# A change to a kernel

A Trainium2 kernel in raw Bass. Each change is traced through the code before it is run; then its result is given, and at the end why.

## The inputs

The reference program's inputs, by name, type and shape:

~~~text
x: float32 [2048, 64]
adj: int32 [2048, 2048]
L0_gnn_Qw: float32 [64, 512]
L0_gnn_Qb: float32 [512]
L0_gnn_Kw: float32 [64, 512]
L0_gnn_Kb: float32 [512]
L0_gnn_Vw: float32 [64, 512]
L0_gnn_Vb: float32 [512]
L0_gnn_a: float32 [8, 1024, 8]
L0_gnn_Pw: float32 [512, 64]
L0_gnn_Pb: float32 [64]
L1_gnn_w_k: float32 [64, 8]
L1_gnn_w_q: float32 [64, 8]
L2_gnn_W: float32 [64, 64]
L2_gnn_a: float32 [128, 1]
~~~

## The kernel

This version passes the check below. Parts that the changes do not touch are left out, as marked.

~~~python
import math
from contextlib import ExitStack
import concourse.bass as bass
from concourse import mybir
P = 128
ALU = mybir.AluOpType
ACT = mybir.ActivationFunctionType
AX = mybir.AxisListType
F32 = mybir.dt.float32
BF16 = mybir.dt.bfloat16
U8 = mybir.dt.uint8
I32 = mybir.dt.int32
LN_EPS = 1e-5
NORM_EPS = 1e-12
BALL_EPS = 1e-7
# ... lines 16 to 19 left out
def gnn_stack(nc, x_d, adj_d, Qw, Qb, Kw, Kb, Vw, Vb, a_rel, Pw, Pb, w_k, w_q, W2, a2, out_d):
    N, D = x_d.shape
    NT = N // P
# ... lines 23 to 27 left out
    HALF = 512
    TW = 2 * HALF
    NB = N // TW
    PARTS = 3
    DA = D + 1
    DX = D + 2
    RING = 16
    BLOCKS = N // HALF
# ... lines 36 to 39 left out
    BLKS = 4
    NINE = PARTS * PARTS
    STAGED = 16
    TB = HALF // P
# ... lines 44 to 48 left out
    with ctx:
# ... lines 50 to 56 left out
        work = sb("work", [P, NT, D])
        ident = sb("ident", [P, P])
# ... lines 59 to 61 left out
        stat = sb("stat", [P, 8, NT])
        small = sb("small", [P, 64])
# ... lines 64 to 73 left out
        at = [0]
        def part(n, shape=None):
            v = big[:, at[0]:at[0] + n]
            at[0] += n
            return v
# ... lines 79 to 100 left out
        at[0] = 0
        wload = part(3 * DM).rearrange("p (w n) -> p w n", w=3)[0:DA, :, :]
        wv = outT[0:DA, 2, 2 * HALF:2 * HALF + DM]
        slot_l, slot_r = [outT[:, 2, 2 * HALF + DM + n * NT * SW // 2:2 * HALF + DM + (n + 1) * NT * SW // 2].bitcast(BF16)
                          .rearrange("p (t r) -> p t r", r=SW) for n in range(2)]
        wide_l, wide_r = [outT[:, 1, n * N // 2:(n + 1) * N // 2].bitcast(BF16).rearrange("p (t g r) -> p t g r", t=NT, r=SW)
                          for n in range(2)]
        wT = part(3 * DC * DA).rearrange("p (w c n) -> p w c n", w=3, c=DC)
        pw = part(DC * D).rearrange("p (c n) -> p c n", c=DC)
        assert at[0] <= H // 2 * N
# ... lines 111 to 114 left out
        at[0] = H // 2 * N
        w2ring = part(W2R * N).rearrange("p (r n) -> p r n", r=W2R)
        assert at[0] <= NT * N
        adj_r = ring.rearrange("p r n -> p (r n)").bitcast(BF16).rearrange("p (r n) -> p r n", n=N)
        ADJ_HOME = [adj_r[:, r, :] for r in range(FIRST)] + [outT[:, 3, r * N // 2:(r + 1) * N // 2].bitcast(BF16) for r in range(2)] + \
            [vrow[:, 1, r * N // 2:(r + 1) * N // 2].bitcast(BF16) for r in range(2)] + \
            [work[:, :, :].rearrange("p t d -> p (t d)").bitcast(BF16),
             h[:, :, :].rearrange("p t d -> p (t d)")[:, 0:N // 2].bitcast(BF16)]
# ... lines 123 to 129 left out
        spare = [vrow[:, n // 2, n % 2 * TW:(n % 2 + 1) * TW] for n in range(4)]
        sq1, sq2, yr = [spare[n].rearrange("p (t d) -> p t d", t=NT) for n in range(3)]
        cent = arel[0:D, :, :, :].rearrange("p r c h -> p (r c h)")
        GROUPS = slice(0, NT - TB), slice(NT - TB, NT)
        y_mean, y_prod = small[:, 24:24 + NT], small[:, 8:8 + NT]
# ... lines 135 to 139 left out
        wflat = work[:, :, :].rearrange("p t d -> p (t d)")
        yflat = y[:, :, :].rearrange("p t d -> p (t d)")
        hT2 = hT[:, 0:N // 2]
# ... lines 143 to 146 left out
        k_slot = hT[:, N // 2:N // 2 + NT * E2 // 4].bitcast(BF16).rearrange("p (t e) -> p t e", t=NT // 2)
        yT = hT
        v2 = y[:, :, :]
        den_t = y[:, :, :].rearrange("p t d -> p (t d)").rearrange("p (b n) -> p b n", b=2)
        Y = [y[:, :, :], h[:, :, 0:D], y[:, :, :], h[:, :, 0:D]]
        APPS = len(Y)
        at[0] = 0
        lhs3 = part(N)
        rden = part(N)
        rdis = part(N)
        NW = 8
        wA = part(NW * HALF).rearrange("p (r n) -> p r n", r=NW)
        wB = part(NW * HALF).rearrange("p (r n) -> p r n", r=NW)
        wC = part(NW * HALF).rearrange("p (r n) -> p r n", r=NW)
        wD = part(NW * HALF).rearrange("p (r n) -> p r n", r=NW)
# ... lines 162 to 169 stand in the diff
        split_d = nc.dram_tensor("split_scratch", [NQ, PARTS, N], BF16, kind="Internal").ap()
        m_d = nc.dram_tensor("max_scratch", [H, N], F32, kind="Internal").ap()
        den_d = nc.dram_tensor("den_scratch", [H * BLOCKS, 4, HALF], F32, kind="Internal").ap()
        rden_d = nc.dram_tensor("rden_scratch", [H * BLOCKS, HALF], F32, kind="Internal").ap()
        names = """x_in w_in a_in l12_in staged0 staged1 vrow_in0 vrow_in1 vrow2 rows_out out_done ids ids2
            ones dve_chain adj_turned adj_copied ln_var ln_std h_ready h_turned hT_ready
            w_turned w_copied wa_done wall_ready s_done mx_done mx_read mxrow mxb tab_in tab_ready split_ready
            split_turned split_copied m_turned m_copied m_out vw_done vw_ready vp_done vp_read vals_done vals_read slots_built slots_turned slots_in v_scaled
# ... lines 178 to 186 stand in the diff
        staged = [s["staged0"], s["staged1"]]
        vrow_in = [s["vrow_in0"], s["vrow_in1"]]
        rrow_in = [s["rrow_in0"], s["rrow_in1"]]
        def bc(v, n=D):
            return v.unsqueeze(2).to_broadcast([P, NT, n])
        TILES0 = H * PER_HEAD
        BY_ROW = H * BLOCKS - 2
        UNITS = TILES0 // 4 * 3
# ... lines 195 to 212 left out
        def _(sp):
            sp.dma_start(x[:, :, :], x_d.rearrange("(t p) d -> p t d", p=P)).then_inc(s["x_in"], 16)
            for n, (w, b) in enumerate(((Qw, Qb), (Kw, Kb), (Vw, Vb))):
                sp.dma_start(wload[0:D, n, :], w).then_inc(s["w_in"], 16)
                sp.dma_start(wload[D:DA, n, :], b.rearrange("(o n) -> o n", o=1)).then_inc(s["w_in"], 16)
# ... lines 218 to 231 left out
            def stage_row(head):
                sp.dma_start(vrow[:, head % 2, :], m_d[head:head + 1, :].to_broadcast([P, N])).then_inc(vrow_in[head % 2], 16)
            def stage_rows(head, q):
                b, g, w = head % 2, q // 2, q % 2
                r0 = 32 * g + NINE * w
                sp.dma_start(op_l[r0:r0 + NINE, b, :],
                             split_d[(2 + w) * H + head, :, :].unsqueeze(1).to_broadcast([PARTS, PARTS, N]))\
                    .then_inc(staged[b], 16)
                sp.dma_start(op_r[r0:r0 + NINE, b, :],
                             split_d[w * H + head, :, :].unsqueeze(0).to_broadcast([PARTS, PARTS, N]))\
                    .then_inc(staged[b], 16)
            def stage_slot(n, c):
                head, q = (n + BLOCKS + 1) // BLOCKS, (n + 1) % BLOCKS * 3 + c
                if 2 <= head < H:
                    if q == 0:
                        stage_row(head)
                    elif q < 9:
# ... lines 249 to 275 left out
            sp.wait_ge(s["out_done"], 16)
        PROLOGUE = [("w", 0), ("fold", 0), ("hT", 0), ("vw", 0), ("s", 0), ("adj", 0), ("adj", 1), ("max", 0), ("adj", 2),
                    ("max", 1), ("value", 0), ("adj", 3), ("value", 1), ("adj", 4), ("tab", 0), ("value", 2), ("adj", 5),
                    ("value", 3), ("adj", 6), ("adj", 7), ("split", 0), ("slots", 0)]
        TILES1 = [(2 * jp + w, b) for jp in range(NT // 2) for b in range(NB) for w in range(2)]
        n1 = len(TILES1)
        def diagonal(jt):
            return (jt, jt // TB, jt % TB, TB)
# ... lines 284 to 295 stand in the diff
            for jt, c, b0, b1 in TILES3[k]:
                yield at * P, jt, c, b0 * P, (b1 - b0) * P
                at += b1 - b0
        def mirrors(k):
            for at, jt, c, i0, width in pieces(k):
                skip = P if c == jt // TB else 0
                if width > skip:
                    yield at + skip, jt, c * TB + (i0 + skip) // P, (width - skip) // P
        FINAL = {}
        for k in range(n3):
            for n, (at, jt, c, i0, width) in enumerate(pieces(k)):
                FINAL[c] = (k, 0, n)
            for n, (at, jt, ib, blocks) in enumerate(mirrors(k)):
                FINAL[jt // TB] = (k, 1, n)
        LAG_T, LAG_M, LAG_S = 4, 5, 6
# ... lines 311 to 313 left out
        def _(pool):
            pool.memset(ident[:, :], 0.0).then_inc(s["ids"], 1)
            pool.memset(identb[:, :], 0.0).then_inc(s["ids"], 1)
            pool.wait_ge(s["ids"], 2)
            for m in (ident, identb):
# ... lines 319 to 337 left out
            def normalise(n):
# ... lines 339 to 341 left out
                dst = accT[:, i0:i0 + HALF] if n < BLOCKS else blk[:, n % BLKS, :]
                pool.tensor_tensor(dst, blk[:, n % BLKS, :], rrow[:, n % 2, :], ALU.mult).then_inc(s["normed"], 1)
# ... lines 344 to 364 left out
            pool.tensor_tensor(h[:, :, 0:D], yr, bc(y_mean), ALU.subtract).then_inc(s["h_copied"], 1)
# ... lines 366 to 368 left out
            pool.tensor_tensor(h[:, :, 0:D], h[:, :, 0:D], bc(stat[:, 2, :]), ALU.mult).then_inc(s["h_copied"], 1)
# ... lines 370 to 374 left out
                                     k_part[:, c, w, :, :, 0:E]).then_inc(s["k_slots"], 1)
            pool.tensor_tensor(x[:, :, :], work[:, :, :], bc(stat[:, 7, :]), ALU.add).then_inc(s["x_back"], 1)
            for k in range(n3 + 1):
                if k < n3:
                    u = k % NW
                    pool.wait_ge(s["logs"], 2 * k + 2)
                    pool.tensor_tensor(wB[:, u, :], wB[:, u, :], wA[:, u, :], ALU.subtract).then_inc(s["ratio"], 1)
                if k >= 1:
# ... lines 383 to 395 stand in the diff
            def link(ins):
                chain[0] += 1
                ins.then_inc(s["dve_chain"], 1)
                dve.wait_ge(s["dve_chain"], chain[0])
            def ts(out, in_, s1, s2, o0, o1=None):
                if o1 is None:
                    return dve.tensor_scalar(out, in_, s1, None, o0)
                return dve.tensor_scalar(out, in_, s1, s2, o0, o1)
            def tt(out, a, b, op):
                return dve.tensor_tensor(out, a, b, op)
            roots = [0]
            def root(dst, var, of=slice(0, NT)):
                ts(stat[:, 4, of], var, 1.0, None, ALU.mult).then_inc(s["ln_var"], 1)
                roots[0] += 1
                dve.wait_ge(s["ln_std"], roots[0])
                link(dve.reciprocal(stat[:, 6, of], stat[:, 5, of]))
                link(tt(stat[:, 6, of], stat[:, 6, of], var, ALU.mult))
                link(tt(stat[:, 6, of], stat[:, 6, of], stat[:, 5, of], ALU.add))
                link(ts(stat[:, 6, of], stat[:, 6, of], 0.5, None, ALU.mult))
                link(dve.reciprocal(dst, stat[:, 6, of]))
            def center(v):
                link(dve.reduce_sum(stat[:, 0, :], v, AX.X))
                link(dve.scalar_tensor_tensor(work[:, :, :], bc(stat[:, 0, :]), -1.0 / D, v, ALU.mult, ALU.add))
            def sum_squares(dst, v, scratch):
                link(tt(scratch, v, v, ALU.mult))
                link(dve.reduce_sum(dst, scratch, AX.X))
            def layer_norm_of(of, signal):
                n = of.stop - of.start
                link(dve.reduce_sum(stat[:, 0, of], x[:, of, :], AX.X))
                link(dve.scalar_tensor_tensor(work[:, of, :], stat[:, 0, of].unsqueeze(2).to_broadcast([P, n, D]), -1.0 / D,
                                              x[:, of, :], ALU.mult, ALU.add))
                link(tt(h[:, of, 0:D], work[:, of, :], work[:, of, :], ALU.mult))
                link(dve.reduce_sum(stat[:, 1, of], h[:, of, 0:D], AX.X))
                link(ts(stat[:, 1, of], stat[:, 1, of], 1.0 / D, LN_EPS, ALU.mult, ALU.add))
                root(stat[:, 2, of], stat[:, 1, of], of)
                dve.scalar_tensor_tensor(h[:, of, 0:D], work[:, of, :], 0.0,
                                         stat[:, 2, of].unsqueeze(2).to_broadcast([P, n, D]), ALU.max, ALU.mult)\
                    .then_inc(s[signal], 1)
            def layer_norm(signal=None):
                center(x[:, :, :])
                sum_squares(stat[:, 1, :], work[:, :, :], h[:, :, 0:D])
                link(ts(stat[:, 1, :], stat[:, 1, :], 1.0 / D, LN_EPS, ALU.mult, ALU.add))
                root(stat[:, 2, :], stat[:, 1, :])
                r = dve.scalar_tensor_tensor(h[:, :, 0:D], work[:, :, :], 0.0, bc(stat[:, 2, :]), ALU.max, ALU.mult)
# ... lines 440 to 443 left out
            def split3(src, rem, dst):
                link(dve.tensor_copy(dst[:, :, 0, :], src))
                link(tt(rem, src, dst[:, :, 0, :], ALU.subtract))
                link(dve.tensor_copy(dst[:, :, 1, :], rem))
                link(tt(rem, rem, dst[:, :, 1, :], ALU.subtract))
                dve.tensor_copy(dst[:, :, 2, :], rem).then_inc(s["split_ready"], 1)
            def copy_h(n, rows):
                dve.wait_ge(s["h_turned"], n)
                dve.tensor_copy(hT[0:rows, 0:N // 2], ps[0:rows, 0:2, :].rearrange("p b n -> p (b n)"))\
                    .then_inc(s["hT_ready"], 1)
            dve.memset(h[:, :, D:DA], 1.0)
            dve.wait_ge(s["x_in"], 16)
            layer_norm("h_ready")
            copy_h(1, DA)
            dve.wait_ge(s["wa_done"], 1)
            dve.tensor_copy(wall[:, :], ps[0:DA, 7, 0:NQ]).then_inc(s["wall_ready"], 1)
            dve.wait_ge(s["vw_done"], 1)
            for w in range(2):
                r = dve.tensor_copy(wv.rearrange("p (c w d) -> p w c d", w=2, d=D)[:, w, :, :],
                                    ps[0:DA, 5 + w, 0:DC * D].rearrange("p (c d) -> p c d", d=D))
# ... lines 464 to 467 left out
            dve.reduce_max(small[:, 0:RH], s_nat[:, RH:2 * RH, :], AX.X).then_inc(s["mx_done"], 1)
            dve.wait_ge(s["mx_read"], 1)
            link(dve.reduce_max(small[0:RH, 20:21], ps[0:RH, 7, 0:P], AX.X))
            ts(small[0:RH, 24:24 + RH], ident[0:RH, 0:RH], small[0:RH, 20:21], None, ALU.mult).then_inc(s["mxrow"], 1)
# ... lines 472 to 485 left out
            ts(etab[:, 3 * RH:3 * RH + H, :], m_nat[:, 0:H, :], ROW_CAP, None, ALU.min).then_inc(s["tab_in"], 1)
# ... lines 487 to 500 left out
            for dst, src in ((wide_l, slot_l), (wide_r, slot_r)):
                dve.tensor_copy(dst, src.unsqueeze(2).to_broadcast([P, NT, P // SW, SW])).then_inc(s["slots_built"], 1)
# ... lines 503 to 515 left out
            def reciprocal_row(n):
# ... lines 517 to 519 left out
                dve.reciprocal(rden0[:, b, :], rden0[:, 2 + b, :]).then_inc(s["rden_ready"], 1)
# ... lines 521 to 533 left out
            dve.reduce_sum(fold2[:, DA:DX], ident[:, 0:P:32], AX.X).then_inc(s["fold_ready"], 1)
# ... lines 535 to 559 left out
            def add_rows(n):
# ... lines 561 to 571 left out
                ts(yr[:, of, :], work[:, of, :], 0.0, None, ALU.max).then_inc(s["relu_ready"], 1)
# ... lines 573 to 586 left out
            ts(y_mean, stat[:, 0, :], 1.0 / D, None, ALU.mult).then_inc(s["means"], 1)
# ... lines 588 to 598 left out
            dve.tensor_copy(w2c[:, D:DX], ps[0:D, 5, 5 * D:5 * D + 2]).then_inc(s["wall_ready"], 1)
# ... lines 600 to 616 left out
            dve.reduce_max(small[:, 0:2], stat[:, 0:2, :].rearrange("p a t -> p (a t)").rearrange("p (t w) -> p w t", w=2),
                           AX.X).then_inc(s["mx_done"], 1)
            dve.wait_ge(s["big_ready"], 1)
            link(dve.reduce_max(small[0:1, 2:4], ps[0:1, 6, 0:2 * P].rearrange("p (w n) -> p w n", w=2), AX.X))
            tt(small[0:1, 4:5], small[0:1, 2:3], small[0:1, 3:4], ALU.mult).then_inc(s["big_b"], 1)
# ... lines 622 to 624 left out
            dve.tensor_copy(kT[0:E2, 0:TW], psb[0:E2, 2, :]).then_inc(s["kq_ready"], 1)
            dve.wait_ge(s["big_s"], 1)
            ts(small[:, 6:7], ps[:, 6, 2 * P:2 * P + 1], -1.0, None, ALU.mult).then_inc(s["big_bias"], 1)
            for k in range(n1):
# ... lines 629 to 631 left out
                tt(e, e, mask[:, jt, b * TW:(b + 1) * TW], ALU.mult).then_inc(s["e_masked"], 1)
# ... lines 633 to 655 left out
            for c in range(BLOCKS):
                of = slice(c * TB, (c + 1) * TB)
                take_y(APPS - 1, c)
                dve.wait_ge(s["y_ready"], (APPS - 1) * BLOCKS + c + 1)
# ... lines 660 to 664 left out
            dve.reduce_max(small[:, 0:1], s2v[:, 1, :], AX.X).then_inc(s["mx_done"], 1)
            dve.wait_ge(s["mx_read"], 2)
            dve.reduce_max(small[0:1, 20:21], ps[0:1, 4, 3 * P:4 * P], AX.X).then_inc(s["mxrow"], 1)
# ... lines 668 to 671 left out
            ts(tab2[:, 2, :], s2v[:, 1, :], SLOPE, None, ALU.mult).then_inc(s["tab_in"], 1)
            dve.wait_ge(s["tab_ready"], 2)
            tt(v2.rearrange("p (b t) d -> p b t d", b=BLOCKS), wh[:, :, :, 0:D],
               tab2[:, 2, :].rearrange("p (b t) -> p b t", b=BLOCKS).unsqueeze(3).to_broadcast([P, BLOCKS, TB, D]), ALU.mult)\
                .then_inc(s["wh_ready"], 1)
            def join_halves(c):
                dve.wait_ge(s["half2_out"], c + 1)
                dve.tensor_tensor(out2T[0:D, c * HALF:(c + 1) * HALF], ps[0:D, c, :], half2[0:D, c, :], ALU.add)\
                    .then_inc(s["acc2_out"], 1)
            for b in range(NB):
                dve.wait_ge(s["vrow2"], 2 * b + 2)
                for jt in range(NT):
                    if jt >= W2R:
                        dve.wait_ge(s["denned2"], b * NT // 2 + (jt - W2R) // 4 * 2 + 2)
# ... lines 686 to 688 left out
                    dve.scalar_tensor_tensor(w2ring[:, jt % W2R, b * TW:(b + 1) * TW], vrow2[:, b * TW:(b + 1) * TW],
                                             tab2[:, 1, jt:jt + 1], mask[:, jt, b * TW:(b + 1) * TW], ALU.max, ALU.mult)\
                        .then_inc(s["gated"], 1)
            join_halves(2)
            join_halves(3)
            dve.wait_ge(s["den2_turned"], 2)
            link(dve.reduce_sum(stat[:, 2, :], ps[:, 4:8, :].rearrange("p b (t w r) -> p (b t) w r", w=4, r=32)[:, :, :, 0], AX.X))
            link(dve.reciprocal(stat[:, 3, :], stat[:, 2, :]))
            dve.wait_ge(s["out_turned"], 2)
            link(tt(y[:, :, :], ps[:, 0:2, :].rearrange("p b (t d) -> p (b t) d", d=D), bc(stat[:, 3, :]), ALU.mult))
            ts(work[:, :, :], y[:, :, :], 0.0, None, ALU.min).then_inc(s["x2"], 1)
            link(dve.scalar_tensor_tensor(x[:, :, :], y[:, :, :], 0.0, x[:, :, :], ALU.max, ALU.add))
            dve.wait_ge(s["x2"], 2)
            link(dve.scalar_tensor_tensor(x[:, :, :], work[:, :, :], 1.0, x[:, :, :], ALU.subtract, ALU.add))
            layer_norm("h3_ready")
            dve.wait_ge(s["h3_ready"], 1)
            link(tt(work[:, :, :], h[:, :, 0:D], h[:, :, 0:D], ALU.mult))
            link(dve.reduce_sum(h[:, :, DA:DX].rearrange("p t o -> p (t o)"), work[:, :, :], AX.X))
            for v in range(2):
                dve.memset(g3[:, v, :, D + v:D + v + 1], 1.0)
                r = dve.tensor_copy(g3[:, v, :, D + 1 - v:D + 2 - v], h[:, :, DA:DX])
            r.then_inc(s["h_ready"], 1)
            for dst, bank, sem, n in ((lhs3, 0, s["h_turned"], 4), (rden, 4, s["g_turned"], 1), (rdis, 0, s["g_turned"], 2)):
                dve.wait_ge(sem, n)
                dve.tensor_copy(dst[0:DX, 0:TW], ps[0:DX, bank:bank + 2, :].rearrange("p b n -> p (b n)"))\
                    .then_inc(s["g_read"], 1)
            top2 = (1.0 - 1e-5) ** 2
            for k in range(n3 + LAG_M):
                if k >= LAG_M:
# ... lines 718 to 720 left out
                    for at, jt, ib, blocks in mirrors(m):
                        r = tt(wA[:, u, at:at + blocks * P].rearrange("p (j n) -> p j n", n=P),
                               ps[:, 2, at:at + blocks * P].rearrange("p (j n) -> p j n", n=P),
                               mask[:, ib:ib + blocks, jt * P:(jt + 1) * P], ALU.mult)
                    r.then_inc(s["mirrored"], 1)
                if k < n3:
                    u = k % NW
                    if k >= NW:
                        dve.wait_ge(s["sums"], k - NW + 1)
                    dve.wait_ge(s["den"], k + 1)
                    ts(wD[:, u, :], ps[:, 0, :], BALL_EPS, top2, ALU.max, ALU.mult).then_inc(s["den_c"], 1)
                if 2 <= k < n3 + 2:
                    u = (k - 2) % NW
                    dve.wait_ge(s["un"], k - 1)
                    dve.scalar_tensor_tensor(wB[:, u, :], wB[:, u, :], -0.5, wA[:, u, :], ALU.mult, ALU.subtract)\
                        .then_inc(s["scl"], 1)
                if k < n3:
# ... lines 738 to 740 left out
                    dve.scalar_tensor_tensor(wB[:, u, :], ps[:, 1, :], BALL_EPS, wD[:, u, :], ALU.max, ALU.min)\
                        .then_inc(s["dis_c"], 1)
                if 3 <= k < n3 + 3:
                    m = k - 3
                    u = m % NW
                    dve.wait_ge(s["scl_e"], m + 1)
                    dve.wait_ge(s["art"], m + 1)
                    tt(wD[:, u, :], ps[:, 3, :], wD[:, u, :], ALU.mult).then_inc(s["wgt"], 1)
                    dve.wait_ge(s["wgt"], m + 1)
                    for at, jt, c, i0, width in pieces(m):
# ... lines 751 to 803 stand in the diff
        @block.scalar
        def _(act):
            def root(n, of=slice(0, NT)):
                act.wait_ge(s["ln_var"], n)
                act.activation(stat[:, 5, of], stat[:, 4, of], ACT.Sqrt).then_inc(s["ln_std"], 1)
            def copy_h(n, rows):
                act.wait_ge(s["h_turned"], n)
                act.activation(hT[0:rows, N // 2:N], ps[0:rows, 2:4, :].rearrange("p b n -> p (b n)"), ACT.Copy)\
                    .then_inc(s["hT_ready"], 1)
            def adj_out(n, bank):
                t, w = n // 2, n % 2
                act.wait_ge(s["adj_turned"], n + 1)
                act.activation(mask[:, w * HB:(w + 1) * HB, t * P:(t + 1) * P],
                               psb[:, bank, :].rearrange("p (j n) -> p j n", n=P), ACT.Copy).then_inc(s["adj_copied"], 1)
            def first_values_out(i):
                act.wait_ge(s["vp_done"], i + 1)
                act.activation(vp[:, 0:EARLY, i * TB:(i + 1) * TB, :].rearrange("p h t d -> p t h d"),
                               ps[:, 5 + i % 2, :].rearrange("p (t h d) -> p t h d", t=TB, d=D), ACT.Copy)\
                    .then_inc(s["vp_read"], 1)
            def values_out(t):
                act.wait_ge(s["vals_done"], t + 1)
                act.activation(vp[:, EARLY:H, t, :], ps[:, slot("value", t), 0:(H - EARLY) * D].rearrange("p (h d) -> p h d", d=D),
                               ACT.Copy).then_inc(s["vals_read"], 1)
            for kind, t in PROLOGUE:
                if kind == "w":
                    act.wait_ge(s["w_turned"], 1)
                    for n in range(3):
                        act.activation(wT[:, n, :, :], ps[:, 4 + n, 0:DC * P].rearrange("p (c n) -> p c n", c=DC)[:, :, 0:DA],
                                       ACT.Copy).then_inc(s["w_copied"], 1)
                    root(1)
                    act.preload_act_table_set("natural_log_exp_and_others")
                elif kind == "adj":
                    adj_out(t, t % 4)
                elif kind == "value":
                    first_values_out(t)
                elif kind == "hT":
                    copy_h(1, DA)
                elif kind == "tab":
# ... lines 842 to 844 left out
                    act.activation(mT[:, :], ps[:, 7, 0:P], ACT.Copy).then_inc(s["m_copied"], 1)
                elif kind == "slots":
                    for b in range(2):
                        act.wait_ge(s["slots_turned"], b + 3)
                        act.activation(op_r[:, 0, b * 2 * HALF:(b + 1) * 2 * HALF], psb[:, 2 + b, :], ACT.Copy)\
                            .then_inc(s["slots_in"], 1)
                    act.wait_ge(s["split_turned"], 1)
                    act.activation(splitT[:, 2 * HALF:], psb[:, 7, HALF:], ACT.Copy).then_inc(s["split_copied"], 1)
            def main_out(n):
# ... lines 854 to 860 left out
                act.activation(blk[:, n % BLKS, :], ps[:, MAIN, :], ACT.Copy).then_inc(s["main_free"], 1)
            def den_out(n):
# ... lines 863 to 865 left out
                act.activation(den_t[:, n % 2, :], ps[:, DEN, :], ACT.Copy).then_inc(s["den_free"], 1)
            def square(dst, src, n):
                act.wait_ge(s["relu_ready"], n + 1)
                act.activation(dst[:, GROUPS[n], :], src[:, GROUPS[n], :], ACT.Square).then_inc(s["squared"], 1)
            def turned_out(bank, cols, n):
                act.wait_ge(s["h_turned"], n + 2)
                o = bank * HALF - n * HALF // 2 + cols.start
                act.activation(hT2[:, o:o + cols.stop - cols.start], ps[:, bank, cols], ACT.Copy)\
                    .then_inc(s["hT_ready"], 1)
            for v in range(LAST):
                for kind, k in trio(v):
                    at_slot = slot(kind, k)
                    if kind == "tile":
                        act.wait_ge(s["crossed"], k + 1)
                        act.activation(ps[:, at_slot, :], ps[:, at_slot, :], ACT.Relu, scale=-1.0).then_inc(s["relus"], 1)
# ... lines 881 to 900 left out
            act.activation(small[0:1, 5:6], small[0:1, 4:5], ACT.Sqrt, scale=1.0 / E).then_inc(s["big_b"], 1)
            act.preload_act_table_set("natural_log_exp_and_others")
            act.wait_ge(s["big_bias"], 1)
            for k in range(n1):
                (jt, b), p2 = TILES1[k], k % 2
                act.wait_ge(s["e_scores"], k + 1)
                act.activation(eT[:, jt, b * TW:(b + 1) * TW], ps[:, 2 * p2:2 * p2 + 2, :].rearrange("p b n -> p (b n)"),
                               ACT.Exp, bias=small[:, 6:7], scale=1.0 / math.sqrt(E)).then_inc(s["e_exp"], 1)
            def y_out(n, c):
# ... lines 910 to 913 left out
                act.activation(yT[:, c * HALF:(c + 1) * HALF], ps[:, 4 + c, :], ACT.Copy).then_inc(s["y_read"], 1)
            def hT_out(c):
                act.wait_ge(s["hc_turned"], c + 1)
                act.activation(hT[0:DA, c * HALF:(c + 1) * HALF], ps[0:DA, c, :], ACT.Copy).then_inc(s["hTc_ready"], 1)
            for n in range(APPS - 1):
                for c in range(BLOCKS):
                    y_out(n, c)
            for c in range(BLOCKS):
                y_out(APPS - 1, c)
                if c >= 2:
                    hT_out(c - 2)
                root(3 + c, slice(c * TB, (c + 1) * TB))
# ... lines 926 to 930 left out
            for c in range(BLOCKS):
                act.wait_ge(s["row_bc"], c + 1)
                act.activation(ps[:, c, :], ps[:, c, :], ACT.Relu, bias=small[:, 40:41]).then_inc(s["relus"], 1)
                act.wait_ge(s["relus"], TILES0 + c + 1)
                act.activation(vrow2[:, c * HALF:(c + 1) * HALF], ps[:, c, :], ACT.Exp, scale=SLOPE - 1.0)\
                    .then_inc(s["vrow2"], 1)
            for b in range(NB):
                for c in (2 * b, 2 * b + 1):
                    act.wait_ge(s["products2"], b * NT + NT - 2 + c % 2 + 1)
                    act.activation(half2[0:D, c, :], ps[D:2 * D, c, :], ACT.Copy).then_inc(s["half2_out"], 1)
                for c in (2 * b, 2 * b + 1):
                    act.wait_ge(s["denned2"], b * NT // 2 + NT // 2 - 2 + c % 2 + 1)
                    act.activation(hT[:, c * HALF:(c + 1) * HALF], ps[:, 4 + c, :], ACT.Copy).then_inc(s["den2_out"], 1)
            act.wait_ge(s["x2"], 1)
            act.activation(work[:, :, :], work[:, :, :], ACT.Exp).then_inc(s["x2"], 1)
            root(7)
            act.preload_act_table_set("natural_log_exp_and_others")
            act.wait_ge(s["h3_ready"], 1)
            for v in range(2):
                act.activation(g3[:, v, :, 0:D], h[:, :, 0:D], ACT.Copy, scale=-2.0).then_inc(s["h2_ready"], 1)
            for dst, bank, sem, n in ((lhs3, 2, s["h_turned"], 4), (rden, 6, s["g_turned"], 1), (rdis, 2, s["g_turned"], 2)):
                act.wait_ge(sem, n)
                act.activation(dst[0:DX, TW:N], ps[0:DX, bank:bank + 2, :].rearrange("p b n -> p (b n)"), ACT.Copy)\
                    .then_inc(s["g_read_b"], 1)
            for k in range(n3 + 2):
                if k < n3:
# ... lines 957 to 961 left out
                if 1 <= k <= n3:
                    u = (k - 1) % NW
                    act.wait_ge(s["ratio"], k)
                    act.activation(wC[:, u, :], wB[:, u, :], ACT.Exp, scale=0.5).then_inc(s["un"], 1)
                    act.wait_ge(s["un"], k)
                    act.activation(wD[:, u, :], wC[:, u, :], ACT.Ln, bias=1.0, scale=1.0 - 1e-5).then_inc(s["l1"], 1)
                    act.wait_ge(s["l1"], k)
                    act.activation(wC[:, u, :], wC[:, u, :], ACT.Ln, bias=1.0, scale=-(1.0 - 1e-5)).then_inc(s["l2"], 1)
                if k >= 2:
                    u = (k - 2) % NW
                    act.wait_ge(s["scl"], k - 1)
# ... lines 973 to 980 stand in the diff
        @block.tensor
        def _(pe):
            def turn(dst_bank, src, rows, sem, n=NT):
                for t in range(n):
                    r = pe.transpose(ps[0:rows, dst_bank + t // 4, t % 4 * P:(t % 4 + 1) * P], src(t), ident[:, :])
                r.then_inc(sem, 1)
            pe.wait_ge(s["ids2"], 2)
            RH = REL * H
            nblk = NQ * PARTS * NT // P
            def weights():
                pe.wait_ge(s["w_in"], 16 * 6)
                for n in range(3):
                    cols = wload[:, n, :].rearrange("k (p c) -> k c p", c=DC) if n < 2 else \
                        wload[:, n, :].rearrange("k (c p) -> k c p", c=DC)
                    for c in range(DC):
                        r = pe.transpose(ps[:, 4 + n, c * P:c * P + DA], cols[:, c, :], ident[0:DA, 0:DA])
# ... lines 997 to 1004 left out
            def features():
                pe.wait_ge(s["h_ready"], 1)
                turn(0, lambda t: h[:, t, 0:DA], DA, s["h_turned"])
            def fold():
                pe.wait_ge(s["w_copied"], 3)
                pe.wait_ge(s["a_in"], 16 * 3)
                for n in range(2):
                    for r in range(REL):
                        for c in range(DC):
                            o = (n * REL + r) * H
                            m = pe.matmul(ps[0:DA, 7, o:o + H], wT[:, n, c, :], arel[:, r, n * DC + c, :],
                                          start=(c == 0), stop=(c == DC - 1))
                m.then_inc(s["wa_done"], 1)
            def value_weights():
                for hh in range(H):
                    c, p0 = hh // 2, hh % 2 * D
                    m = pe.matmul(ps[0:DA, 5 + hh % 2, c * D:(c + 1) * D], wT[p0:p0 + D, 2, c, :], pw[p0:p0 + D, c, :],
                                  start=True, stop=True)
                m.then_inc(s["vw_done"], 1)
            def score_vectors():
                pe.wait_ge(s["hT_ready"], 2)
                pe.wait_ge(s["wall_ready"], 1)
                for t in range(NT):
                    m = pe.matmul(ps[:, 4, t * NQ:(t + 1) * NQ], hT[0:DA, t * P:(t + 1) * P], wall[:, :],
                                  start=True, stop=True)
                m.then_inc(s["s_done"], 1)
            def first_values(i):
# ... lines 1032 to 1034 left out
                for j in range(TB):
                    m = pe.matmul(ps[:, 5 + i % 2, j * EARLY * D:(j + 1) * EARLY * D], hT[0:DA, (i * TB + j) * P:(i * TB + j + 1) * P],
                                  wv[:, 0:EARLY * D], start=True, stop=True)
                m.then_inc(s["vp_done"], 1)
            def maxima(step):
                if step == 0:
                    pe.wait_ge(s["mx_done"], 1)
                    pe.transpose(ps[0:RH, 7, 0:P], small[:, 0:RH], ident[:, :]).then_inc(s["mx_read"], 1)
                elif step == 1:
                    pe.wait_ge(s["mxrow"], 1)
                    pe.wait_ge(s["ones"], 1)
                    pe.matmul(ps[:, 7, P:P + RH], onesf[0:RH, :], small[0:RH, 24:24 + RH], start=True, stop=True)\
# ... lines 1047 to 1135 left out
            def earlier_heads():
# ... lines 1137 to 1146 left out
                pe.transpose(ps[0:D, 4, 0:D], w2[:, :], ident[0:D, 0:D]).then_inc(s["w_turned"], 1)
# ... lines 1148 to 1219 left out
            pe.matmul(ps[:, 6, 2 * P:2 * P + 1], onesf[0:1, :], small[0:1, 5:6], start=True, stop=True).then_inc(s["big_s"], 1)
# ... lines 1221 to 1243 left out
            def turn_y(n, c):
                pe.wait_ge(s["y_read"], n * BLOCKS + c + 1)
# ... lines 1246 to 1250 left out
            def turn_h(c):
                pe.wait_ge(s["hc_ready"], c + 1)
                for t in range(c * TB, (c + 1) * TB):
                    r = pe.transpose(ps[0:DA, c, t % TB * P:(t % TB + 1) * P], h[:, t, 0:DA], ident[:, :])
                r.then_inc(s["hc_turned"], 1)
            def values2(c):
                pe.wait_ge(s["hTc_ready"], c + 1)
# ... lines 1258 to 1261 left out
            def row_scores(c):
                pe.wait_ge(s["hTc_ready"], c + 1)
                pe.matmul(ps[:, c, :], w2c[:, D:DA].to_broadcast([D, P]), hT[0:D, c * HALF:(c + 1) * HALF],
                          start=True, stop=True).then_inc(s["row_bc"], 1)
            pe.wait_ge(s["wall_ready"], 2)
            for n in range(1, APPS):
                for c in range(BLOCKS):
                    pe.wait_ge(s["y_read"], (n - 1) * BLOCKS + c + 1)
                    for jp in range(NT // 2):
# ... lines 1271 to 1274 left out
                        elif jp == 2:
                            turn_y(n, c - 1)
                        elif n == APPS - 1 and c >= 2 and jp == 6:
                            turn_h(c - 2)
                        elif n == APPS - 1 and c == 3 and jp == 4:
# ... lines 1280 to 1286 left out
            turn_y(APPS - 1, BLOCKS - 1)
# ... lines 1288 to 1295 left out
            pe.transpose(ps[0:1, 4, 3 * P:4 * P], small[:, 0:1], ident[:, :]).then_inc(s["mx_read"], 1)
            pe.wait_ge(s["mxrow"], 2)
            pe.matmul(ps[:, 4, 3 * P - 1:3 * P], onesf[0:1, :], small[0:1, 20:21], start=True, stop=True).then_inc(s["mxb"], 1)
            row_scores(2)
            row_scores(3)
            def turn_out(b):
                pe.wait_ge(s["den2_out"], 2 * b + 2)
                for t in range(b * HB, (b + 1) * HB):
                    r = pe.transpose(ps[:, 4 + t // 4, t % 4 * P:(t % 4 + 1) * P], hT[:, t * P:(t + 1) * P], ident[:, :])
                r.then_inc(s["den2_turned"], 1)
                pe.wait_ge(s["acc2_out"], 2 * b + 2)
                for t in range(b * HB, (b + 1) * HB):
                    r = pe.transpose(ps[:, t // 8, t % 8 * D:(t % 8 + 1) * D], out2T[0:D, t * P:(t + 1) * P], ident[0:D, 0:D])
                r.then_inc(s["out_turned"], 1)
            pe.wait_ge(s["wh_ready"], 1)
            for b in range(NB):
                for jp in range(NT // 2):
                    pe.wait_ge(s["gated"], b * NT + 2 * jp + 2)
                    for c in (2 * b, 2 * b + 1):
# ... lines 1315 to 1319 left out
                        m.then_inc(s["products2"], 1)
                    if jp % 2:
                        for c in (2 * b, 2 * b + 1):
# ... lines 1323 to 1327 left out
                            m.then_inc(s["denned2"], 1)
                    if b == 1 and jp == 4:
                        turn_out(0)
            turn_out(1)
            pe.wait_ge(s["h_ready"], 2)
            pe.wait_ge(s["h2_ready"], 2)
            turn(0, lambda t: h[:, t, :], DX, s["h_turned"])
            turn(4, lambda t: g3[:, 0, t, :], DX, s["g_turned"])
            pe.wait_ge(s["g_read"], 1)
            pe.wait_ge(s["g_read_b"], 1)
# ... lines 1338 to 1344 stand in the diff
                            pe.wait_ge(read, k)
                        for at, jt, c, i0, width in pieces(k):
                            r = pe.matmul(ps[:, bank, at:at + width], lhs3[0:DX, jt * P:(jt + 1) * P],
                                          rhs[0:DX, c * HALF + i0:c * HALF + i0 + width], start=True, stop=True)
                        r.then_inc(sem, 1)
                m = k - LAG_T
                if 0 <= m < n3:
                    pe.wait_ge(s["wgt"], m + 1)
                    if m >= 1:
                        pe.wait_ge(s["mirrored"], m)
                    for at, jt, ib, blocks in mirrors(m):
                        for o in range(at, at + blocks * P, P):
                            r = pe.transpose(ps[:, 2, o:o + P], wD[:, m % NW, o:o + P], ident[:, :])
                    r.then_inc(s["turned3"], 1)
                m = k - LAG_S
                if m >= 0:
                    u = m % NW
                    pe.wait_ge(s["wm3"], m + 1)
                    for n, (at, jt, c, i0, width) in enumerate(pieces(m)):
                        pe.matmul(ps[0:DX, 4 + c, i0:i0 + width], h[:, jt, :], wC[:, u, at:at + width], start=(jt == 0),
                                  stop=(FINAL[c] == (m, 0, n)))
                    pe.wait_ge(s["mirrored"], m + 1)
                    for n, (at, jt, ib, blocks) in enumerate(mirrors(m)):
                        for j in range(blocks):
                            r = pe.matmul(ps[0:DX, 4 + jt // TB, jt % TB * P:jt % TB * P + P], h[:, ib + j, :],
# ... lines 1370 to 1379 stand in the diff
    import numpy as _np
    import concourse.bacc as _bacc
    from concourse import mybir as _mybir
    from concourse.bass_utils import run_bass_kernel_spmd as _run
    nc = _bacc.Bacc("TRN2", target_bir_lowering=False, num_devices=1)
    arrays, args = {}, []
    for name in _INS:
        a = _np.ascontiguousarray(inputs[name])
        arrays[f"in_{name}_dram"] = a
        args.append(nc.dram_tensor(f"in_{name}_dram", a.shape, _mybir.dt.from_np(a.dtype), kind="ExternalInput").ap())
# ... lines 1390 to 1393 left out
~~~

## The check

Each version is built for the chip and then run in the instruction-level simulator with its race detector on. The run must end, and the outputs must be finite and agree with the reference within bounds. A version can fail by a data race, a semaphore race, a deadlock, NaN or inf, wrong values, a read of memory that it has not written, or a refusal by the build. The simulator fills memory that was never written with NaN and refuses most reads of bytes that still belong to an earlier tile. The race detector takes semaphore waits and drains, with what follows from them, as order. Queue order serves between TensorE's matmuls and transposes, except in the row-tile case below; on another engine it does not order a compute instruction's write after an earlier compute instruction's read, whatever the distance. It also counts as data races, when nothing orders them, two engines on one PSUM bank and 32-partition quadrant, reads included; two matmuls from different row tiles of one tiling mode into one bank and quadrant; and two Pool instructions in which different Q7 cores both read or both write the same 16 partitions, the cores being counted from each operand's start partition. A wait on an engine's compute instruction covers its earlier compute instructions. Most reads of SBUF or PSUM bytes last written under another tensor's name are refused, padding included.

## Change 1, to the kernel above

~~~diff
--- before.py
+++ after.py
@@ -162,8 +162,7 @@
         assert at[0] <= NT * N
         at[0] = 3 * N
         g3 = part(2 * NT * DX).rearrange("p (v t d) -> p v t d", v=2, t=NT)
-        at[0] = 3 * N
-        z = part(NT * DX).rearrange("p (t d) -> p t d", t=NT)
+        at[0] = NT * N - 2 * NT * D
         w3 = part(NT * D).rearrange("p (t d) -> p t d", t=NT)
         ps = ctx.enter_context(nc.psum_tensor("ps", [P, 8, HALF], F32))
         psb = ps[:, :, :].rearrange("p b n -> p (b n)").bitcast(BF16).rearrange("p (b n) -> p b n", b=8)
@@ -178,9 +177,9 @@
             based crossed relus floored selected products denned main_free den_free den_dma den_in rden_ready rden_dma rrow_in0 rrow_in1 normed added
             last_den last_rows acc_rows out_turned fold_ready x_ready q_slots k_slots kq_parts relu_ready squared means scaled x_back wkq_ready cent_done h_copied kq_ready kqn_done big_ready kq_t big_b big_s
             big_bias e_scores e_exp e_masked e_products y_read y_turned y_ready y_products wh_done
-            wh_ready s2_done hc_ready hc_turned hTc_ready row_bc gated products2 denned2 half2_out acc2_out den2_out den2_turned
+            wh_ready hc_ready hc_turned hTc_ready row_bc gated products2 denned2 half2_out acc2_out den2_out den2_turned
             x2 den dis den_c dis_c logs ratio un l1 l2 art scl scl_e wgt wm3 turned3
-            mirrored sums z_turned th_in th h3_ready h2_ready beta_ready s2_scaled v_ready h_dot coef_ready
+            mirrored sums z_turned th_in th h3_ready h2_ready beta_ready dotted z_scaled last_read y_ready3 y_squared coef_ready
             h_scaled g_turned g_read g_read_b""".split()
         s = {n: ctx.enter_context(nc.semaphore(n)) for n in names}
         adj_in = [ctx.enter_context(nc.semaphore(f"adj_in{n}")) for n in range(NHOME)]
@@ -284,12 +283,12 @@
         TILES3 = [[diagonal(0)]] + [[(0, c, 0, TB)] for c in range(1, BLOCKS)]
         for jt in range(1, NT):
             TILES3 += [[(jt, c, 0, TB)] for c in range(BLOCKS - 1, jt // TB, -1)]
+            if jt % (2 * TB) == TB:
+                TILES3.append([diagonal(jt - 2), diagonal(jt + 2)])
             if jt % TB == 0:
                 TILES3.append([diagonal(jt)])
             elif jt % TB == 3:
                 TILES3.append([diagonal(jt - 2), diagonal(jt)])
-            elif jt % (2 * TB) == TB + 2:
-                TILES3.append([diagonal(jt - TB), diagonal(jt)])
         n3 = len(TILES3)
         def pieces(k):
             at = 0
@@ -383,13 +382,8 @@
                     u = (k - 1) % NW
                     pool.wait_ge(s["l2"], k)
                     pool.tensor_tensor(wD[:, u, :], wD[:, u, :], wC[:, u, :], ALU.subtract).then_inc(s["art"], 1)
-            hf = h[:, :, 0:D]
-            pool.wait_ge(s["beta_ready"], 1)
-            pool.tensor_tensor(y[:, :, :], z[:, :, 0:D], bc(stat[:, 0, :]), ALU.mult).then_inc(s["s2_scaled"], 1)
-            pool.wait_ge(s["v_ready"], 1)
-            pool.tensor_tensor(work[:, :, :], hf, y[:, :, :], ALU.mult).then_inc(s["h_dot"], 1)
             pool.wait_ge(s["coef_ready"], 1)
-            pool.tensor_tensor(work[:, :, :], hf, bc(stat[:, 4, :]), ALU.mult).then_inc(s["h_scaled"], 1)
+            pool.tensor_tensor(work[:, :, :], h[:, :, 0:D], bc(stat[:, 4, :]), ALU.mult).then_inc(s["h_scaled"], 1)
         @block.vector
         def _(dve):
             chain = [0]
@@ -751,53 +745,66 @@
                         r = tt(wC[:, u, at:at + width], wD[:, u, at:at + width],
                                mask[:, jt, c * HALF + i0:c * HALF + i0 + width], ALU.mult)
                     r.then_inc(s["wm3"], 1)
-            dve.wait_ge(s["sums"], n3)
-            dve.tensor_copy(yT[0:DX, 0:TW], ps[0:DX, 4:6, :].rearrange("p b n -> p (b n)")).then_inc(s["y_read"], 1)
-            dve.wait_ge(s["z_turned"], 1)
-            link(dve.tensor_copy(z[:, :, :], ps[:, 0:4, :].rearrange("p b (t d) -> p (b t) d", d=P)[:, :, 0:DX]))
             hf, n2 = h[:, :, 0:D], h[:, :, DA:DX].rearrange("p t o -> p (t o)")
-            S2, S1, S3 = z[:, :, 0:D], z[:, :, D], z[:, :, DA]
-            def dot(dst, a, b):
-                link(tt(w3[:, :, :], a, b, ALU.mult))
-                link(dve.reduce_sum(dst, w3[:, :, :], AX.X))
-            beta, c2 = stat[:, 0, :], stat[:, 1, :]
-            yy = small[:, 40:40 + NT]
+            z4 = ps[:, 4:8, :].rearrange("p b (t d) -> p b t d", d=P)
+            def by_bank(v):
+                return v.rearrange("p (b t) d -> p b t d", t=TB)
+            def by_bank1(v):
+                return v.rearrange("p (b t) -> p b t", t=TB)
+            beta, c2, hS, a, t2 = stat[:, 0, :], stat[:, 1, :], stat[:, 2, :], stat[:, 3, :], stat[:, 5, :]
+            s13 = stat[:, 7, :]
+            yy, rc2, hy = small[:, 40:40 + NT], small[:, 24:24 + NT], small[:, 8:8 + NT]
+            half_ball = 0.5 * (1.0 - 1e-5)
             ts(beta, n2, -1.0, 1.0, ALU.mult, ALU.add).then_inc(s["beta_ready"], 1)
             dve.wait_ge(s["beta_ready"], 1)
             link(ts(c2, beta, BALL_EPS, None, ALU.max))
-            dot(stat[:, 2, :], hf, S2)
-            link(dve.scalar_tensor_tensor(stat[:, 2, :], stat[:, 2, :], -2.0, S1, ALU.mult, ALU.add))
-            link(tt(stat[:, 2, :], stat[:, 2, :], S3, ALU.add))
-            link(tt(work[:, :, :], hf, bc(stat[:, 2, :]), ALU.mult))
-            dve.wait_ge(s["s2_scaled"], 1)
-            link(tt(y[:, :, :], y[:, :, :], work[:, :, :], ALU.subtract))
-            ts(y[:, :, :], y[:, :, :], 0.5 * (1.0 - 1e-5), None, ALU.mult).then_inc(s["v_ready"], 1)
-            dve.wait_ge(s["v_ready"], 1)
-            dot(yy, y[:, :, :], y[:, :, :])
-            link(ts(stat[:, 3, :], yy, 1e-30, None, ALU.max))
-            root(stat[:, 7, :], stat[:, 3, :])
-            link(tt(stat[:, 6, :], stat[:, 6, :], c2, ALU.mult))
-            link(ts(stat[:, 6, :], stat[:, 6, :], BALL_EPS, None, ALU.max))
-            link(dve.reciprocal(stat[:, 7, :], stat[:, 6, :]))
-            link(tt(stat[:, 7, :], stat[:, 7, :], c2, ALU.mult))
-            dve.reciprocal(stat[:, 3, :], stat[:, 7, :]).then_inc(s["th_in"], 1)
-            dve.wait_ge(s["h_dot"], 1)
-            link(dve.reduce_sum(stat[:, 2, :], work[:, :, :], AX.X))
+            link(dve.reciprocal(rc2, c2))
+            def dots(b0, b1):
+                of = slice(b0 * TB, b1 * TB)
+                link(tt(by_bank(w3)[:, b0:b1, :, :], by_bank(hf)[:, b0:b1, :, :], z4[:, b0:b1, :, 0:D], ALU.mult))
+                dve.reduce_sum(by_bank1(s13)[:, b0:b1, :], z4[:, b0:b1, :, D:DX], AX.X).then_inc(s["dotted"], 1)
+                link(dve.reduce_sum(hS[:, of], w3[:, of, :], AX.X))
+            dve.wait_ge(s["z_turned"], BLOCKS - 1)
+            dots(0, BLOCKS - 1)
+            dve.wait_ge(s["sums"], n3)
+            dve.tensor_copy(yT[0:DX, N - HALF // 2:N], ps[0:DX, 7, HALF // 2:HALF]).then_inc(s["last_read"], 1)
+            dve.wait_ge(s["z_turned"], BLOCKS)
+            dots(BLOCKS - 1, BLOCKS)
+            dve.wait_ge(s["dotted"], 2)
+            link(dve.scalar_tensor_tensor(a, hS, -2.0, s13, ALU.mult, ALU.add))
+            link(tt(work[:, :, :], hf, bc(a), ALU.mult))
+            dve.wait_ge(s["z_scaled"], 1)
+            tt(y[:, :, :], y[:, :, :], work[:, :, :], ALU.subtract).then_inc(s["y_ready3"], 1)
+            tt(hy, beta, hS, ALU.mult)
+            link(tt(a, a, n2, ALU.mult))
+            link(tt(hy, hy, a, ALU.subtract))
+            dve.wait_ge(s["y_squared"], 1)
+            link(dve.reduce_sum(yy, w3[:, :, :], AX.X))
+            ts(stat[:, 4, :], yy, half_ball ** 2, 1e-30, ALU.mult, ALU.max).then_inc(s["ln_var"], 1)
+            roots[0] += 1
+            dve.wait_ge(s["ln_std"], roots[0])
+            link(dve.reciprocal(stat[:, 6, :], stat[:, 5, :]))
+            link(tt(stat[:, 6, :], stat[:, 6, :], stat[:, 4, :], ALU.mult))
+            link(tt(stat[:, 6, :], stat[:, 6, :], stat[:, 5, :], ALU.add))
+            link(dve.scalar_tensor_tensor(stat[:, 6, :], stat[:, 6, :], 0.5, c2, ALU.mult, ALU.mult))
+            dve.scalar_tensor_tensor(stat[:, 3, :], stat[:, 6, :], BALL_EPS, rc2, ALU.max, ALU.mult).then_inc(s["th_in"], 1)
+            dve.wait_ge(s["th_in"], 1)
+            link(dve.reciprocal(stat[:, 7, :], stat[:, 3, :]))
             dve.wait_ge(s["th"], 1)
-            link(tt(stat[:, 5, :], stat[:, 5, :], stat[:, 7, :], ALU.mult))
-            link(tt(stat[:, 2, :], stat[:, 2, :], stat[:, 5, :], ALU.mult))
-            link(tt(stat[:, 3, :], yy, stat[:, 5, :], ALU.mult))
-            link(tt(stat[:, 3, :], stat[:, 3, :], stat[:, 5, :], ALU.mult))
-            link(ts(stat[:, 2, :], stat[:, 2, :], 2.0, 1.0, ALU.mult, ALU.add))
-            link(tt(stat[:, 4, :], stat[:, 2, :], stat[:, 3, :], ALU.add))
-            link(tt(stat[:, 3, :], stat[:, 3, :], n2, ALU.mult))
-            link(tt(stat[:, 2, :], stat[:, 2, :], stat[:, 3, :], ALU.add))
-            link(ts(stat[:, 2, :], stat[:, 2, :], BALL_EPS, None, ALU.max))
-            link(dve.reciprocal(stat[:, 2, :], stat[:, 2, :]))
+            link(dve.scalar_tensor_tensor(t2, t2, half_ball, stat[:, 7, :], ALU.mult, ALU.mult))
+            tt(hy, hy, t2, ALU.mult)
+            link(tt(yy, yy, t2, ALU.mult))
+            tt(beta, beta, t2, ALU.mult)
+            ts(hy, hy, 2.0, 1.0, ALU.mult, ALU.add)
+            link(tt(yy, yy, t2, ALU.mult))
+            tt(stat[:, 4, :], hy, yy, ALU.add)
+            link(tt(yy, yy, n2, ALU.mult))
+            link(tt(hy, hy, yy, ALU.add))
+            link(ts(hy, hy, BALL_EPS, None, ALU.max))
+            link(dve.reciprocal(stat[:, 2, :], hy))
+            link(tt(beta, beta, stat[:, 2, :], ALU.mult))
             tt(stat[:, 4, :], stat[:, 4, :], stat[:, 2, :], ALU.mult).then_inc(s["coef_ready"], 1)
-            link(tt(stat[:, 2, :], beta, stat[:, 2, :], ALU.mult))
-            link(tt(stat[:, 2, :], stat[:, 2, :], stat[:, 5, :], ALU.mult))
-            link(tt(y[:, :, :], y[:, :, :], bc(stat[:, 2, :]), ALU.mult))
+            link(tt(y[:, :, :], y[:, :, :], bc(beta), ALU.mult))
             link(tt(x[:, :, :], x[:, :, :], y[:, :, :], ALU.add))
             dve.wait_ge(s["h_scaled"], 1)
             tt(x[:, :, :], x[:, :, :], work[:, :, :], ALU.add).then_inc(s["x_ready"], 4)
@@ -973,8 +980,19 @@
                     if k >= 3:
                         act.wait_ge(s["wgt"], k - 2)
                     act.activation(ps[:, 3, :], wB[:, u, :], ACT.Exp).then_inc(s["scl_e"], 1)
-            act.wait_ge(s["sums"], n3)
-            act.activation(yT[0:DX, TW:N], ps[0:DX, 6:8, :].rearrange("p b n -> p (b n)"), ACT.Copy).then_inc(s["y_read"], 1)
+            for c in range(BLOCKS):
+                end = N if c < BLOCKS - 1 else N - HALF // 2
+                end = min((c + 1) * HALF, end)
+                act.wait_ge(s["sums"], FINAL[c][0] + 1)
+                act.activation(yT[0:DX, c * HALF:end], ps[0:DX, 4 + c, 0:end - c * HALF], ACT.Copy).then_inc(s["y_read"], 1)
+            act.wait_ge(s["beta_ready"], 1)
+            for t in range(NT):
+                if t % HALF == 0 or t == NT - TB:
+                    act.wait_ge(s["dotted"], t * 2 // NT + 1)
+                r = act.activation(y[:, t, :], ps[:, 4 + t // TB, t % TB * P:t % TB * P + D], ACT.Copy, scale=stat[:, 0, t:t + 1])
+            r.then_inc(s["z_scaled"], 1)
+            act.wait_ge(s["y_ready3"], 1)
+            act.activation(w3[:, :, :], y[:, :, :], ACT.Square).then_inc(s["y_squared"], 1)
             root(8)
             act.wait_ge(s["th_in"], 1)
             act.activation(stat[:, 5, :], stat[:, 3, :], ACT.Tanh).then_inc(s["th"], 1)
@@ -1338,7 +1356,17 @@
             turn(0, lambda t: g3[:, 1, t, :], DX, s["g_turned"])
             pe.wait_ge(s["g_read"], 3)
             pe.wait_ge(s["g_read_b"], 3)
+            def turn_sums(c):
+                pe.wait_ge(s["y_read"], APPS * BLOCKS + c + 1)
+                if c == BLOCKS - 1:
+                    pe.wait_ge(s["last_read"], 1)
+                for t in range(c * TB, (c + 1) * TB):
+                    r = pe.transpose(ps[:, 4 + c, t % TB * P:t % TB * P + DX], yT[0:DX, t * P:(t + 1) * P], ident[0:DX, 0:DX])
+                r.then_inc(s["z_turned"], 1)
             for k in range(n3 + LAG_S):
+                if k == n3 + LAG_S - 1:
+                    for c in range(BLOCKS - 1):
+                        turn_sums(c)
                 if k < n3:
                     for bank, rhs, sem, read in ((0, rden, s["den"], s["den_c"]), (1, rdis, s["dis"], s["dis_c"])):
                         if k >= 1:
@@ -1370,10 +1398,7 @@
                                           wA[:, u, at + j * P:at + (j + 1) * P], start=False,
                                           stop=(FINAL[jt // TB] == (m, 1, n) and j == blocks - 1))
                     r.then_inc(s["sums"], 1)
-            pe.wait_ge(s["y_read"], APPS * BLOCKS + 2)
-            for t in range(NT):
-                r = pe.transpose(ps[:, t // 4, t % 4 * P:t % 4 * P + DX], yT[0:DX, t * P:(t + 1) * P], ident[0:DX, 0:DX])
-            r.then_inc(s["z_turned"], 1)
+            turn_sums(BLOCKS - 1)
 _INS = ['x', 'adj', 'L0_gnn_Qw', 'L0_gnn_Qb', 'L0_gnn_Kw', 'L0_gnn_Kb', 'L0_gnn_Vw', 'L0_gnn_Vb', 'L0_gnn_a',
         'L0_gnn_Pw', 'L0_gnn_Pb', 'L1_gnn_w_k', 'L1_gnn_w_q', 'L2_gnn_W', 'L2_gnn_a']
 def kernel(**inputs):
~~~

### Trace

**1. Hunks.**
- H1: `z` removed; `w3` placed at `NT * N - 2 * NT * D` in `big`.
- H2: `s2_done`, `s2_scaled`, `v_ready`, `h_dot` dropped; `dotted`, `z_scaled`, `last_read`, `y_ready3`, `y_squared` added.
- H3: `TILES3` reordered, which moves `FINAL`.
- H4: Pool loses two products and the waits on `beta_ready`, `v_ready`.
- H5: VectorE tail reads `z4` (PSUM banks 4–7), copies the last 256 columns of bank 7, inlines `root`.
- H6: ScalarE copies banks 4–7 to `yT` block by block, scales `z4` into `y`, squares `y` into `w3`.
- H7: `turn_sums(0..2)` inside the last TensorE trip, writing banks 4–6.
- H8: `turn_sums(3)` after the loop, bank 7.

**2. Sizes.** `join_halves(3)` and `turn` over four banks give BLOCKS = 4, N = 2048, NT = 16. TB = 4. `t % 8 * D` filling a 512-column bank gives D = 64, DX = 66.

**3. `w3`.** It starts at 32768 − 2048 = 30720 and ends at 31744. `wD` ends at 3·2048 + 4·8·512 = 22528, so the rings do not overlap it. Earlier users of those words (`eT` among them) finished before `h3_ready`. `mask` is defined in omitted lines; VectorE's last `mask` reads are covered by its later `link` waits. `w3` is written by `dots` before any read.

**4. `s2_done`.** No printed line uses it; omitted lines are not visible.

**5. `TILES3`.**
- Before: diagonals 0, (1,3), 4, (2,6), (5,7), 8, (9,11), 12, (10,14), (13,15).
- After: at jt = 4, (2,6) then 4; at jt = 12, (10,14) then 12. Coverage and n3 are unchanged. Widths: diagonal 2 has 2 blocks, diagonal 6 has 2, total 512.
- Count: jt 0: 4 tiles (k 0–3); jt 1–3: 9 + 1 (k 4–13); jt 4: k 14, 15, (2,6) = 16, (4) = 17; jt 5–7: k 18–23, (5,7) = 24; jt 8: 25, (8) = 26; jt 9–11: 27–29, (9,11) = 30; (10,14) = 31, (12) = 32, (13,15) = 33. n3 = 34.
- `FINAL`: block 0 at k 16, block 1 at 24, block 2 at 31, block 3 at 33.
- `start=(jt == 0)` stays on k 0–3, the first matmuls of each bank, so no open sum is cleared.

**6. ScalarE copies against TensorE.** The waits are `sums` ≥ 17, 25, 32, 34. After m = 31 TensorE writes only bank 7 (m = 32, 33: c = 3, jt // TB = 3). Copies of banks 4–6 therefore meet no matmul. `y_read` stands at 16 beforehand; the copies give 17–20, matching `APPS * BLOCKS + c + 1`.

Can `turn_sums(0..2)` at k = 39 deadlock? It needs `sums` ≥ 32, incremented at k = 37. ScalarE's loop needs `wgt` ≤ 33 and `scl` ≤ 34, fed by TensorE work at k ≤ 33. No cycle. m = 33 follows, then `sums` = 34.

**7. Bank 7 after `sums` = 34.**
- ScalarE, c = 3: `end` = 2048 − 256 = 1792; `act.wait_ge(s["sums"], FINAL[c][0] + 1)` is ≥ 34; it reads `ps[0:DX, 7, 0:256]`.
- VectorE: `dve.wait_ge(s["sums"], n3)` is ≥ 34; it reads `ps[0:DX, 7, HALF // 2:HALF]`.

Both read bank 7, partitions 0–65, quadrants 0–2. The passing code split these copies by bank (4:6 and 6:8); here they share one.

Does ScalarE's read precede VectorE's? VectorE's waits before its copy are `beta_ready`, its own links, `z_turned` ≥ 3 and `sums` ≥ 34. `z_turned` = 3 follows `y_read` ≥ 19, which is the c = 2 copy, not c = 3. `sums` = 34 follows `wm3` and `mirrored`. None covers the c = 3 copy.

Does VectorE's read precede ScalarE's? ScalarE waits only on `sums` before the c = 3 copy; `last_read` is waited on by TensorE alone, and `dotted` comes later in ScalarE's stream. No order exists.

The Trainium skill, "PSUM — Partial Sum Buffer", states that two engines on one bank and quadrant collide, reads against reads and disjoint columns included. The check counts this as a data race. Followed to failure.

**8. `turn_sums(3)`.** It waits `y_read` ≥ 20 and `last_read` ≥ 1, so its writes into bank 7 follow both readers. Closed by those two waits.

**9. `dots`.** `dots(0, 3)` reads banks 4–6 after `z_turned` ≥ 3, which also covers ScalarE's copies of those banks. One PSUM tensor input per instruction, fp32: legal. Columns 0:66 of each 128 block are written by the transposes on all 128 partitions. `dotted` reaches 1, then 2 after `dots(3, 4)`; the wait for 2 is VectorE's own, and both increments come from one engine.

**10. ScalarE scaling loop.** `t % HALF == 0` holds for t = 0 only: wait `dotted` ≥ 1. t = 12: 24 // 16 + 1 = 2. `dotted` sits on the last PSUM reader of each `dots`, so banks 4–6 and then bank 7 pass from VectorE to ScalarE in order. The scale `stat[:, 0, t]` is covered by `beta_ready`; its later overwrite follows `z_scaled`.

**11. Square into `w3`.** `y_ready3` follows the linked `hS` reductions that read `w3`; `y_squared` orders the next reduction and the later write of `y`.

**12. Unlinked VectorE instructions.** `tt(hy, beta, hS)` is covered by the next link. After `th`: `tt(hy, hy, t2)` is covered by the linked `yy` product before `ts(hy, ...)`, which the next link covers. `tt(stat[:, 4, :], hy, yy)` has no link, and the next line `tt(yy, yy, n2)` writes `yy`. That is a write after a read on one engine with no wait, which the check does not order. A second data race, later than step 7.

**13. Root and Tanh.** `ln_var` and `ln_std` reach 8, as with `root(8)`. Tanh writes `stat[:, 5]` after `th_in`, which follows the linked reads of it. Pool's write of `work` follows `coef_ready`, covering VectorE's read at `y_ready3`.

**14. Weighing.** No cycle, illegal operand or unwritten read shows in the printed lines. Step 7 lacks any order on every schedule and is met first; step 12 gives the same class of failure afterwards. The forecast is a data race, a PSUM conflict between ScalarE and VectorE on bank 7.

Verdict before the run: it fails with a data race (chance of passing: 3 in 100).

### Result

The version failed with a data race.

~~~text
PsumBankConflict: PSUM bank conflict (core 0): DVE READ(ps) and the earlier Activation READ(ps) both use PSUM bank 7, partitions 0-31, and nothing orders them: the earlier instruction is Activation instruction #935 and engine DVE is only synchronized with Activation instructions through #934.
Prior Instruction I-6310 : ACT Activation wait:S[sums]>=34 out=[dt.float32@hT_set+1536:[[2048, 66], [1, 256]]] in=[dt.float32@ps_set+3584:[[4096, 66], [1, 256]], 0, 1, 0] func=ActivationFunctionType.Copy  update:S[y_read]++1
Current Instruction I-4282 : DVE TensorCopy wait:S[sums]>=34 out=[dt.float32@hT_set+1792:[[2048, 66], [1, 256]]] in=[dt.float32@ps_set+3840:[[4096, 66], [1, 256]]]  update:S[last_read]++1
~~~

## Trying a fix

Step 7 found it: Activation #935 is the c = 3 copy of bank 7, while DVE is synchronized through #934. The `last_read` copy needs `y_read` ≥ 20, which counts that copy. Step 12's unlinked read of `yy` gets a link too.

~~~diff
--- before.py
+++ after.py
@@ -768,4 +768,5 @@
             dots(0, BLOCKS - 1)
             dve.wait_ge(s["sums"], n3)
+            dve.wait_ge(s["y_read"], (APPS + 1) * BLOCKS)
             dve.tensor_copy(yT[0:DX, N - HALF // 2:N], ps[0:DX, 7, HALF // 2:HALF]).then_inc(s["last_read"], 1)
             dve.wait_ge(s["z_turned"], BLOCKS)
@@ -798,5 +799,5 @@
             ts(hy, hy, 2.0, 1.0, ALU.mult, ALU.add)
             link(tt(yy, yy, t2, ALU.mult))
-            tt(stat[:, 4, :], hy, yy, ALU.add)
+            link(tt(stat[:, 4, :], hy, yy, ALU.add))
             link(tt(yy, yy, n2, ALU.mult))
             link(tt(hy, hy, yy, ALU.add))
~~~

`y_read` reaches 16 before the tail and 20 only when ScalarE's bank 7 copy completes, so the two reads are ordered. That copy waits on nothing from VectorE's tail, hence no cycle. The added link raises `dve_chain` and its own counter together, and orders the write of `yy` after its read. What remains is a fault in the rearranged tail that the early stop hid, or a clash with omitted lines; both seem less likely than a pass. Chance of passing: 85 in 100.

The patched version passed the check.

The pass confirms that the added wait orders the two readers of bank 7; the patched version was not run on a chip. It cures the fault. The two half-copies can no longer overlap, so the split between the engines gives up its overlap in this bank. The `link` on the read of `yy` was not tested alone, so the pass does not show that it was needed.

## Why change 1 failed

The deciding rule is that two engines may not use one PSUM bank and quadrant at once, reads and disjoint columns included. It comes from the check's text and from the Trainium skill, "PSUM — Partial Sum Buffer". Before the change both engines were also released by `sums` alone, but they read separate banks, `4:6` and `6:8`. A chip can go wrong too: that page reports status 1004 and wrong data for overlapping readers (not run for this kernel).

The trace in hindsight. Step 7 decided it, and it holds; n3 = 34 and `FINAL` at 16, 24, 31, 33 recount correctly.

Step 12's "A second data race" is not borne out. The patched version links that read, so its pass says nothing about the unlinked form. The first kernel, though, passes with the same shape: `tt(stat[:, 4, :], stat[:, 4, :], stat[:, 2, :], ALU.mult)` has no wait before the next line writes `stat[:, 2, :]`. The printed lines do not show why the check accepts it, and that pass settles nothing for the chip. Step 14 repeats the claim.

Step 6 is false at "TensorE writes only bank 7": `turn_sums(0..2)` writes banks 4–6 at k = 39, ordered by `y_read` ≥ 17, 18, 19. Its "fed by TensorE work at k ≤ 33" is one trip short: by the printed lags, VectorE's trip 35, which raises `wgt` to 33 and `scl` to 34, first reads the transposes of m = 30, made at k = 34. That is still before k = 39, so "No cycle" holds.

Steps 3, 4 and 13 rested partly on left-out lines; the patched version clears `w3`, `s2_done` and the root count for the check.

To carry over. When a PSUM copy is split between ScalarE and VectorE, compute the bank and quadrant of each share, above all on the last trip. Disjoint columns of one bank and quadrant still need an order between the two readers, by a wait or a chain of waits, and a shared wait on the producer gives none.
